# A change to a kernel

A Trainium2 kernel in raw Bass. Each change is traced through the code before it is run; then its result is given, and at the end why.

## The inputs

From the reference program:

~~~python
kernel_name = 'mk_sandwich_d1_jaxref_r8_7b3f67'
_drawn_inputs = setup_inputs
def setup_inputs(seed: int=0):
    np.random.seed(seed)
    _w = jnp.asarray
    def _L0_attn_setup():
        import jax, jax.numpy as jnp
        import numpy as np
        B, S, D, H, HD = (2, 256, 128, 16, 64)
        key = jax.random.key(seed)
        ks = jax.random.split(key, 5)
        sc = 1.0 / np.sqrt(D)
        return {'x': jax.random.normal(ks[0], (B, S, D), jnp.float32), 'Wq': jax.random.normal(ks[1], (D, H, HD), jnp.float32) * sc, 'bq': jnp.zeros((H, HD), jnp.float32), 'Wk': jax.random.normal(ks[2], (D, H, HD), jnp.float32) * sc, 'bk': jnp.zeros((H, HD), jnp.float32), 'Wv': jax.random.normal(ks[3], (D, H, HD), jnp.float32) * sc, 'bv': jnp.zeros((H, HD), jnp.float32), 'Wo': jax.random.normal(ks[4], (H, HD, D), jnp.float32) * (1.0 / np.sqrt(H * HD)), 'bo': jnp.zeros((D,), jnp.float32)}
    _L0_attn_in = _L0_attn_setup()
    def _L0_ffn_setup():
        import jax, jax.numpy as jnp
        import numpy as np
        D_MODEL, D_FF, RANK = (128, 512, 32)
        B, S = (4, 512)
        key = jax.random.key(seed)
        ks = jax.random.split(key, 7)
        return {'x': jax.random.normal(ks[0], (B, S, D_MODEL), dtype=jnp.float32), 'U1': jax.random.normal(ks[1], (D_MODEL, RANK), dtype=jnp.float32) * 0.02, 'V1': jax.random.normal(ks[2], (RANK, D_FF), dtype=jnp.float32) * 0.02, 'b1': jnp.zeros((D_FF,), dtype=jnp.float32), 'U2': jax.random.normal(ks[3], (D_FF, RANK), dtype=jnp.float32) * 0.02, 'V2': jax.random.normal(ks[4], (RANK, D_MODEL), dtype=jnp.float32) * 0.02, 'b2': jnp.zeros((D_MODEL,), dtype=jnp.float32)}
    _L0_ffn_in = _L0_ffn_setup()
    _d = {'L0_attn_x': _L0_attn_in['x'], 'L0_attn_Wq': _L0_attn_in['Wq'], 'L0_attn_bq': _L0_attn_in['bq'], 'L0_attn_Wk': _L0_attn_in['Wk'], 'L0_attn_bk': _L0_attn_in['bk'], 'L0_attn_Wv': _L0_attn_in['Wv'], 'L0_attn_bv': _L0_attn_in['bv'], 'L0_attn_Wo': _L0_attn_in['Wo'], 'L0_attn_bo': _L0_attn_in['bo'], 'L0_ffn_U1': _L0_ffn_in['U1'], 'L0_ffn_V1': _L0_ffn_in['V1'], 'L0_ffn_b1': _L0_ffn_in['b1'], 'L0_ffn_U2': _L0_ffn_in['U2'], 'L0_ffn_V2': _L0_ffn_in['V2'], 'L0_ffn_b2': _L0_ffn_in['b2']}
    _x0 = _d['L0_attn_x']
    _d['L0_attn_x'] = jax.random.normal(jax.random.fold_in(jax.random.key(seed), 1), (2, 2048, 128), dtype=_x0.dtype)
    del _x0
    return _d
def setup_inputs(seed=0):
    import zlib
    import numpy as np
    out = dict(_drawn_inputs(seed))
    spreads = {'L0_attn_bq': (0.0, 0.269),
     'L0_attn_bk': (0.0, 0.8),
     'L0_attn_bv': (0.0, 0.1),
     'L0_attn_bo': (0.0, 0.1),
     'L0_ffn_b1': (0.0, 0.408),
     'L0_ffn_b2': (0.0, 0.1)}
    factors = {'L0_ffn_U1': 8.0, 'L0_ffn_V1': 8.0, 'L0_ffn_U2': 3.36, 'L0_ffn_V2': 2.795}
    for name, (base, spread) in spreads.items():
        noise = np.random.default_rng([zlib.crc32(name.encode()), seed]).standard_normal(out[name].shape)
        drawn = base * np.exp(spread * noise) if base else spread * noise
        out[name] = jnp.asarray(drawn.astype(out[name].dtype))
    for name, factor in factors.items():
        out[name] = (out[name] * factor).astype(out[name].dtype)
    return out
~~~

## The kernel

This version passes the check below.

~~~python
import concourse.bass as bass
from concourse import mybir
from contextlib import ExitStack
F32 = mybir.dt.float32
F32R = mybir.dt.float32r
ALU = mybir.AluOpType
ACT = mybir.ActivationFunctionType
AX = mybir.AxisListType
P = 128
B, S, D = 2, 2048, 128
H, HD = 16, 64
FF, RANK = 512, 32
EPS = 1e-5
PAIRS = H // 2
T = S // P
CH = 512
NC = S // CH
TC = CH // P
STEPS = NC * T
PRING = 4
SCALE = float(HD) ** -0.5
SCORE_N = 2 * STEPS
PV_N = STEPS
MAXN = 2 * TC * NC * NC
DVE_TILES = [0, 2, 5, 8, 11, 15]
POOL_TILES = [t for t in range(T) if t not in DVE_TILES]
DVE_ADDS, POOL_ADDS = len(DVE_TILES) - 1, len(POOL_TILES) - 1
DVE_SUM_N, POOL_SUM_N = NC * DVE_ADDS, NC * POOL_ADDS
TAIL_DMA_N = NC * 2 * 16
KQ_N = 2 * NC
KQ_DMA_N = 6 * 16 * NC // 2
M_DMA_N = 2 * 16 * NC // 2
W_DMA_N = 6 * 16 // B
WO_DMA_N = 16 // B
UNIT_COUNTS = sorted({SCORE_N, PV_N, MAXN, DVE_SUM_N, POOL_SUM_N, TAIL_DMA_N, NC * 16, KQ_N, KQ_DMA_N, M_DMA_N, NC, W_DMA_N, WO_DMA_N})
K_AT = [0, 1, 2, 3]
V_AT = [8, 12, 18, 20]
Q_AT = [4, 16, 30, 44]
PAIRS_OF_MAX = TC * NC * NC
MAX_FIRST = 8
def max_step(r):
    return MAX_FIRST + r * (STEPS - MAX_FIRST) // PAIRS_OF_MAX
M_LAG = 4
M_AT = [max_step(TC * NC * (c + 1) - 1) + M_LAG for c in range(NC)]
M_LATE = M_AT[-1] - STEPS
def prep_order():
    ops = [(K_AT[c], "K", c) for c in range(NC)] + [(V_AT[c], "V", c) for c in range(NC)]
    ops += [(Q_AT[c], "Q", c) for c in range(NC)] + [(M_AT[c], "M", c) for c in range(NC - 1)]
    return sorted(ops)
PREP = prep_order()
SUM_AT, DENOM_AT, RECIP_AT, NORM_AT, WO_AT, Y_AT = 2, 3, 6, 10, 11, 12
WORK_BANKS = 4
def step_uses(st):
    c, kt = st // T, st % T
    done = (c - 1, "this") if c else (NC - 1, "before")
    uses = []
    if kt == DENOM_AT:
        uses.append(("L", *done))
    if kt == WO_AT:
        uses.append(("Wo", *done))
    uses += [(kind, pc, "next") for at_step, kind, pc in PREP if at_step == st]
    if st == M_LATE:
        uses.append(("M", NC - 1, "this"))
    pairs = [r for r in range(PAIRS_OF_MAX) if max_step(r) == st]
    return [("max", 2 * r + h, "next") for r in pairs for h in range(2)] + uses
UNIT_USES = [use for st in range(STEPS) for use in step_uses(st)]
assert len(UNIT_USES) % WORK_BANKS == 0
BANK = {(kind, n): k % WORK_BANKS for k, (kind, n, _) in enumerate(UNIT_USES)}
def build(nc, x, Wq, bq, Wk, bk, Wv, bv, Wo, bo, U1, V1, b1, U2, V2, b2, out):
    x_v = x.rearrange("b (t p) d -> p (b t) d", p=P)
    out_v = out.rearrange("b (t p) d -> p (b t) d", p=P)
    wq_v = Wq.rearrange("d (i h) k -> i d (h k)", h=2)
    wk_v = Wk.rearrange("d (i h) k -> i d (h k)", h=2)
    wv_v = Wv.rearrange("d (i h) k -> i d (h k)", h=2)
    wo_v = Wo.rearrange("(i h) k m -> i (h k) m", h=2)
    bq_v = bq.rearrange("(i h) k -> i (h k)", h=2)
    bk_v = bk.rearrange("(i h) k -> i (h k)", h=2)
    bv_v = bv.rearrange("(i h) k -> i (h k)", h=2)
    ctx = ExitStack()
    with ctx:
        def sb(name, shape, dt=F32):
            return ctx.enter_context(nc.sbuf_tensor(name, shape, dt))
        def sem(name):
            return ctx.enter_context(nc.semaphore(name))
        ident = sb("ident", [P, P])
        ones = sb("ones", [P, HD])
        xnT = sb("xnT", [P, B * S])
        y_acc = sb("y_acc", [P, B * T, D])
        w_qkv = sb("w_qkv", [P, 3, P])
        b_qk = sb("b_qk", [P, 2])
        b_v = sb("b_v", [P, P])
        w_o = sb("w_o", [P, D])
        k_dup = [sb(f"k_dup{b}", [P, 2, S], F32R) for b in range(B)]
        k_low = [sb(f"k_low{b}", [HD + 1, 2, S], F32R) for b in range(B)]
        q_split = sb("q_split", [P, 2, S], F32R)
        q_max = sb("q_max", [HD + 1, 2, S], F32R)
        v_sb = [sb(f"v_sb{b}", [P, T, P]) for b in range(B)]
        kq_f32 = sb("kq_f32", [P, 2, CH])
        k_hi = sb("k_hi", [P, 2, CH], F32R)
        k_lo = sb("k_lo", [P, 2, CH], F32R)
        q_hi = sb("q_hi", [P, 2, CH], F32R)
        q_lo = sb("q_lo", [P, 2, CH], F32R)
        probs = sb("probs", [P, PRING, 2, CH])
        dve_sum = sb("dve_sum", [P, 2, CH])
        pool_sum = sb("pool_sum", [P, 2, CH])
        sum_all = sb("sum_all", [P, 2, CH])
        denom = sb("denom", [P, CH])
        denom_col = sb("denom_col", [P, CH // HD])
        o_norm = sb("o_norm", [P, CH])
        max_part = sb("max_part", [P, 2, 2 * TC, NC])
        neg_max = sb("neg_max", [P, 2, 2 * TC])
        max_rows = sb("max_rows", [2 * TC, 2, P], F32R)
        ln_stats = sb("ln_stats", [P, 2, TC, 6])
        ln_mv = sb("ln_mv", [P, 2, TC, 2])
        ln_rstd = sb("ln_rstd", [P, 2, TC])
        ln_var = sb("ln_var", [P, 2, TC])
        minus_half = sb("minus_half", [P, TC])
        denom_dram = nc.dram_tensor("denom_scratch", (2, CH), F32, kind="Internal").ap()
        def bank(name):
            return ctx.enter_context(nc.psum_tensor(name, [P, CH], F32))
        score_ps = [bank(f"score_ps{h}") for h in range(2)]
        work = [bank(f"work{n}") for n in range(WORK_BANKS)]
        o_ps = [bank(f"o_ps{n}") for n in range(2)]
        names = """half_ready eps_added const_ready x_in0 x_in1 stats_done mv_done rstd_done xn_done xnT_ps_ready xnT_done y_init
            w_in wo_in k_ps q_ps v_ps m_ps kq_evac kq_hi_done kq_split v_done
            m_evac k_dma0 k_dma1 q_dma0 q_dma1 m_dma0 m_dma1 ones_row
            score_ready exp_done pv_done dve_sum_done pool_sum_done recip_done denom_copied col_dma scratch_dma denom_dma sum_all_done
            denom_ps_ready denom_done o_norm_done wo_ps_ready y_done max_ready max_done neg_max_done""".split()
        s = {n: sem(n) for n in names}
        k_dma, q_dma, m_dma = ([s[f"{n}_dma{j}"] for j in range(2)] for n in "kqm")
        class Pair:
            def __init__(self, eng, number, base, spare, shift=0):
                self.eng, self.number, self.base, self.spare, self.shift = eng, number, base, spare, shift
            def __add__(self, n):
                return Pair(self.eng, self.number, self.base, self.spare, self.shift + n)
            def __sub__(self, n):
                return self + -n
        def at(unit, per_unit, n):
            i, b = unit
            n += b * per_unit
            if isinstance(i, int):
                return i * B * per_unit + n
            n += i.shift * B * per_unit
            if n == 0:
                return i.base[per_unit]
            spare = i.spare.pop(0)
            i.spare.append(spare)
            i.eng.reg_add(spare, i.base[per_unit], n)
            return spare
        def number(i):
            return i if isinstance(i, int) else i.number + i.shift
        def is_first(unit):
            return isinstance(unit[0], int) and unit == (0, 0)
        def following(unit):
            i, b = unit
            return (i, 1) if b == 0 else (i + 1, 0)
        class Pe:
            def __init__(self, pe):
                self.pe = pe
                self.user = {}
            def take(self, kind, n, unit):
                bank = BANK[kind, n]
                if bank in self.user:
                    was, k, w = self.user[bank]
                    if was == "max":
                        self.pe.wait_ge(s["max_done"], at(w, MAXN, k + 1))
                    elif was in "KQ":
                        self.pe.wait_ge(s["kq_evac"], at(w, KQ_N, k + 1 + (NC if was == "Q" else 0)))
                    elif was == "V":
                        self.pe.wait_ge(s["v_done"], at(w, NC, k + 1))
                    elif was == "M":
                        self.pe.wait_ge(s["m_evac"], at(w, NC, k + 1))
                    elif was == "L":
                        self.pe.wait_ge(s["denom_copied"], at(w, NC, k + 1))
                    else:
                        self.pe.wait_ge(s["y_done"], at(w, NC, k + 1))
                self.user[bank] = (kind, n, unit)
                return work[bank]
            def project(self, v, kind, c):
                pe, b = self.pe, v[1]
                proj_ps = self.take(kind, c, v)
                cols = slice(b * S + c * CH, b * S + (c + 1) * CH)
                if kind == "K":
                    if c == 0:
                        pe.wait_ge(s["w_in"], at((v[0], 0), W_DMA_N, 6 * 16))
                    nc.tensor.matmul(proj_ps[:], w_qkv[:, 1, :], xnT[:, cols],
                                     start=True, stop=True).then_inc(s["k_ps"], 1)
                elif kind == "Q":
                    nc.tensor.matmul(proj_ps[:], w_qkv[:, 0, :], xnT[:, cols],
                                     start=True, stop=True).then_inc(s["q_ps"], 1)
                elif kind == "V":
                    for t in range(TC):
                        at0 = b * S + c * CH + t * P
                        last = nc.tensor.matmul(proj_ps[:, t * P:(t + 1) * P], xnT[:, at0:at0 + P],
                                                w_qkv[:, 2, :], start=True, stop=True)
                    last.then_inc(s["v_ps"], 1)
                else:
                    pe.wait_ge(s["neg_max_done"], at(v, NC, c + 1))
                    nc.tensor.matmul(proj_ps[0:2 * TC, 0:P], neg_max[:, c % 2, :], ident[:],
                                     start=True, stop=True).then_inc(s["m_ps"], 1)
            def max_pair(self, v, r):
                pe, b = self.pe, v[1]
                c, qt, kc = r // (TC * NC), r // NC % TC, r % NC
                if qt == 0 and kc == 0:
                    pe.wait_ge(s["kq_hi_done"], at(v, KQ_N, NC + c + 1))
                if r == 0:
                    for j in range(2):
                        pe.wait_ge(k_dma[j], at(v, KQ_DMA_N, KQ_DMA_N))
                for h in range(2):
                    max_ps = self.take("max", 2 * r + h, v)
                    rows = slice(h * HD, (h + 1) * HD)
                    nc.tensor.matmul(max_ps[:], q_hi[rows, c % 2, qt * P:(qt + 1) * P],
                                     k_dup[b][rows, h, kc * CH:(kc + 1) * CH],
                                     start=True, stop=True).then_inc(s["max_ready"], 1)
            def scores(self, u, st):
                pe, b = self.pe, u[1]
                c, kt = st // T, st % T
                cols, keys = slice(c * CH, (c + 1) * CH), slice(kt * P, (kt + 1) * P)
                if kt == 0:
                    pe.wait_ge(q_dma[c % 2], at(u, KQ_DMA_N, 6 * 16 * (c // 2 + 1)))
                    pe.wait_ge(m_dma[c % 2], at(u, M_DMA_N, 2 * 16 * (c // 2 + 1)))
                if st == 0 and is_first(u):
                    pe.wait_ge(s["ones_row"], 2)
                for h in range(2):
                    n = 2 * st + h
                    if not (is_first(u) and n < 2):
                        pe.wait_ge(s["exp_done"], at(u, SCORE_N, n - 1))
                    nc.tensor.matmul(score_ps[h][:], k_dup[b][:, h, keys], q_split[:, h, cols],
                                     start=True, stop=False)
                    nc.tensor.matmul(score_ps[h][:], k_low[b][:, h, keys], q_max[:, h, cols],
                                     start=False, stop=True).then_inc(s["score_ready"], 1)
            def values(self, u, st):
                pe, b = self.pe, u[1]
                c, kt = st // T, st % T
                if kt == 0 and not (is_first(u) and c < 2):
                    pe.wait_ge(s["o_norm_done"], at(u, NC, c - 1))
                if st == 0:
                    pe.wait_ge(s["v_done"], at(u, NC, NC))
                for h in range(2):
                    pe.wait_ge(s["exp_done"], at(u, SCORE_N, 2 * st + h + 1))
                    last = nc.tensor.matmul(o_ps[c % 2][h * HD:(h + 1) * HD, :],
                                            v_sb[b][:, kt, h * HD:(h + 1) * HD],
                                            probs[:, st % PRING, h, :],
                                            start=(kt == 0), stop=(kt == T - 1))
                last.then_inc(s["pv_done"], 1)
            def denominators(self, u, c):
                pe = self.pe
                pe.wait_ge(s["sum_all_done"], at(u, NC, c + 1))
                tail_ps = self.take("L", c, u)
                for h in range(2):
                    last = nc.tensor.matmul(tail_ps[h * HD:(h + 1) * HD, :], ones[:], sum_all[:, h, :],
                                            start=True, stop=True)
                last.then_inc(s["denom_ps_ready"], 1)
            def out_projection(self, u, c):
                pe = self.pe
                pe.wait_ge(s["o_norm_done"], at(u, NC, c + 1))
                if c == 0 and u[1] == 0:
                    pe.wait_ge(s["wo_in"], at(u, WO_DMA_N, 16))
                tail_ps = self.take("Wo", c, u)
                for t in range(TC):
                    last = nc.tensor.matmul(tail_ps[:, t * D:(t + 1) * D], o_norm[:, t * P:(t + 1) * P],
                                            w_o[:], start=True, stop=True)
                last.then_inc(s["wo_ps_ready"], 1)
            def prepare_alone(self, v):
                for _, kind, c in PREP:
                    if kind == "M":
                        continue
                    self.project(v, kind, c)
                    if kind == "Q":
                        for r in range(TC * NC * c, TC * NC * (c + 1)):
                            self.max_pair(v, r)
                        if c < NC - 1:
                            self.project(v, "M", c)
            def unit(self, u, before, last=False):
                whose = {"before": before, "this": u, "next": None if last else following(u)}
                if before is not None:
                    ended = {"this": before, "next": u}
                    for kind, n, who in UNIT_USES[-WORK_BANKS:]:
                        self.user[BANK[kind, n]] = (kind, n, ended[who])
                for st in range(STEPS):
                    self.scores(u, st)
                    uses = [(kind, n, whose[who]) for kind, n, who in step_uses(st) if whose[who] is not None]
                    pairs = [n // 2 for kind, n, _ in uses if kind == "max" and n % 2 == 0]
                    for r in pairs[:1]:
                        self.max_pair(whose["next"], r)
                    if st:
                        self.values(u, st - 1)
                    elif before is not None:
                        self.values(before, STEPS - 1)
                    for r in pairs[1:]:
                        self.max_pair(whose["next"], r)
                    for kind, n, unit in uses:
                        if kind == "L":
                            self.denominators(unit, n)
                        elif kind == "Wo":
                            self.out_projection(unit, n)
                        elif kind != "max":
                            self.project(unit, kind, n)
        def act_evac(act, v, kind, c):
            proj_ps = work[BANK[kind, c]] if kind != "V" else None
            if kind in "KQ":
                n = c + (NC if kind == "Q" else 0)
                act.wait_ge(s["k_ps" if kind == "K" else "q_ps"], at(v, NC, c + 1))
                if not (is_first(v) and n < 2):
                    act.wait_ge(s["kq_split"], at(v, KQ_N, n - 1))
                j = 1 if kind == "K" else 0
                hi = k_hi if kind == "K" else q_hi
                if not (is_first(v) and c < 2):
                    dma = k_dma if kind == "K" else q_dma
                    act.wait_ge(dma[c % 2], at(v, KQ_DMA_N, 6 * 16 * (c // 2)))
                    if kind == "Q":
                        act.wait_ge(s["max_ready"], at(v, MAXN, 2 * TC * NC * (c - 1)))
                nc.scalar.activation(hi[:, c % 2, :], proj_ps[:], ACT.Identity,
                                     bias=b_qk[:, j:j + 1]).then_inc(s["kq_hi_done"], 1)
                nc.scalar.activation(kq_f32[:, n % 2, :], proj_ps[:], ACT.Identity,
                                     bias=b_qk[:, j:j + 1]).then_inc(s["kq_evac"], 1)
            elif kind == "M":
                act.wait_ge(s["m_ps"], at(v, NC, c + 1))
                if not (is_first(v) and c < 2):
                    act.wait_ge(m_dma[c % 2], at(v, M_DMA_N, 2 * 16 * (c // 2)))
                nc.scalar.activation(max_rows[:, c % 2, :], proj_ps[0:2 * TC, 0:P],
                                     ACT.Copy).then_inc(s["m_evac"], 1)
        def act_denom(act, u, c):
            act.wait_ge(s["denom_ps_ready"], at(u, NC, c + 1))
            if not (is_first(u) and c == 0):
                act.wait_ge(s["o_norm_done"], at(u, NC, c))
            nc.scalar.activation(denom[:], work[BANK["L", c]][:], ACT.Copy).then_inc(s["denom_copied"], 1)
        def act_unit(act, u, before, last=False):
            v = following(u)
            for st in range(STEPS):
                for h in range(2):
                    act.wait_ge(s["score_ready"], at(u, SCORE_N, 2 * st + h + 1))
                    if h == 0 and not (is_first(u) and st < PRING):
                        act.wait_ge(s["pv_done"], at(u, PV_N, st - PRING + 1))
                        if st >= PRING or before is not None:
                            w, ws = (u, st - PRING) if st >= PRING else (before, st - PRING + STEPS)
                            wc, wk = ws // T, ws % T
                            if wk in DVE_TILES:
                                act.wait_ge(s["dve_sum_done"], at(w, DVE_SUM_N, wc * DVE_ADDS + max(DVE_TILES.index(wk), 1)))
                            else:
                                act.wait_ge(s["pool_sum_done"], at(w, POOL_SUM_N, wc * POOL_ADDS + max(POOL_TILES.index(wk), 1)))
                    nc.scalar.activation(probs[:, st % PRING, h, :], score_ps[h][:], ACT.Exp,
                                         scale=SCALE).then_inc(s["exp_done"], 1)
                done = (u, st // T - 1) if st >= T else (before, NC - 1)
                if done[0] is not None and st % T == DENOM_AT:
                    act_denom(act, *done)
                if not last:
                    for at_step, kind, pc in PREP:
                        if at_step == st:
                            act_evac(act, v, kind, pc)
                if st == M_LATE:
                    act_evac(act, u, "M", NC - 1)
        def dve_max(dve, v, r):
            for h in range(2):
                c, qt, kc = r // (TC * NC), r // NC % TC, r % NC
                dve.wait_ge(s["max_ready"], at(v, MAXN, 2 * r + h + 1))
                if qt == 0 and kc == 0 and h == 0 and not (is_first(v) and c < 2):
                    dve.wait_ge(s["neg_max_done"], at(v, NC, c - 1))
                nc.vector.reduce_max(max_part[:, c % 2, h * TC + qt, kc:kc + 1], work[BANK["max", 2 * r + h]][:],
                                     AX.X).then_inc(s["max_done"], 1)
        def dve_neg_max(dve, v, c):
            dve.wait_ge(s["max_done"], at(v, MAXN, 2 * TC * NC * (c + 1)))
            if not (is_first(v) and c < 2):
                dve.wait_ge(s["m_ps"], at(v, NC, c - 1))
            nc.vector.tensor_reduce(neg_max[:, c % 2, :], max_part[:, c % 2, :, :], AX.X, ALU.max,
                                    negate=True).then_inc(s["neg_max_done"], 1)
        def dve_v(dve, v, c, before_v):
            b = v[1]
            dve.wait_ge(s["v_ps"], at(v, NC, c + 1))
            if c == 0 and before_v is not None:
                dve.wait_ge(s["pv_done"], at(before_v, PV_N, PV_N))
            nc.vector.tensor_tensor(v_sb[b][:, c * TC:(c + 1) * TC, :],
                                    work[BANK["V", c]][:].rearrange("p (t n) -> p t n", t=TC),
                                    b_v[:].unsqueeze(1).to_broadcast([P, TC, P]), ALU.add).then_inc(s["v_done"], 1)
        def dve_tail(dve, u, c, kt):
            if kt == SUM_AT:
                dve.wait_ge(s["dve_sum_done"], at(u, DVE_SUM_N, (c + 1) * DVE_ADDS))
                dve.wait_ge(s["pool_sum_done"], at(u, POOL_SUM_N, (c + 1) * POOL_ADDS))
                if not (is_first(u) and c == 0):
                    dve.wait_ge(s["denom_ps_ready"], at(u, NC, c))
                nc.vector.tensor_tensor(sum_all[:], dve_sum[:], pool_sum[:], ALU.add).then_inc(s["sum_all_done"], 1)
            if kt == RECIP_AT:
                dve.wait_ge(s["col_dma"], at(u, TAIL_DMA_N, 2 * 16 * (c + 1)))
                nc.vector.reciprocal(denom_col[:], denom_col[:]).then_inc(s["recip_done"], 1)
            if kt == NORM_AT:
                dve.wait_ge(s["denom_dma"], at(u, TAIL_DMA_N, 2 * 16 * (c + 1)))
                dve.wait_ge(s["pv_done"], at(u, PV_N, (c + 1) * T))
                if not (is_first(u) and c == 0):
                    dve.wait_ge(s["wo_ps_ready"], at(u, NC, c))
                nc.vector.tensor_tensor(o_norm[:], o_ps[c % 2][:], denom[:], ALU.mult).then_inc(s["o_norm_done"], 1)
            if kt == Y_AT:
                b = u[1]
                dve.wait_ge(s["wo_ps_ready"], at(u, NC, c + 1))
                part = y_acc[:, b * T + c * TC:b * T + (c + 1) * TC, :]
                nc.vector.tensor_tensor(part, work[BANK["Wo", c]][:].rearrange("p (t n) -> p t n", t=TC), part,
                                        ALU.add).then_inc(s["y_done"], 1)
        def add_tile(eng, u, st, tiles, done, total):
            c, kt = st // T, st % T
            k, adds = tiles.index(kt), len(tiles) - 1
            if k == 0:
                return
            eng.wait_ge(s["exp_done"], at(u, SCORE_N, 2 * st + 2))
            if k == 1:
                if not (is_first(u) and c == 0):
                    eng.wait_ge(s["sum_all_done"], at(u, NC, c))
                so_far = probs[:, (st - kt + tiles[0]) % PRING, :, :]
            else:
                eng.wait_ge(done, at(u, NC * adds, c * adds + k - 1))
                so_far = total[:]
            eng.tensor_tensor(total[:], so_far, probs[:, st % PRING, :, :], ALU.add).then_inc(done, 1)
        def dve_unit(dve, u, before, last=False):
            v = following(u)
            for st in range(STEPS):
                c, kt = st // T, st % T
                if not last:
                    for r in range(PAIRS_OF_MAX):
                        if max_step(r) == st:
                            dve_max(dve, v, r)
                    for at_step, kind, pc in PREP:
                        if kind == "V" and at_step == st:
                            dve_v(dve, v, pc, before)
                        if kind == "M" and at_step - 1 == st:
                            dve_neg_max(dve, v, pc)
                if st == M_LATE - 1:
                    dve_neg_max(dve, u, NC - 1)
                if kt in (SUM_AT, RECIP_AT, NORM_AT, Y_AT):
                    done = (u, c - 1) if c else (before, NC - 1)
                    if done[0] is not None:
                        dve_tail(dve, *done, kt)
                if st and (st - 1) % T in DVE_TILES:
                    add_tile(dve, u, st - 1, DVE_TILES, s["dve_sum_done"], dve_sum)
                elif st == 0 and before is not None and T - 1 in DVE_TILES:
                    add_tile(dve, before, STEPS - 1, DVE_TILES, s["dve_sum_done"], dve_sum)
        def pool_split(pool, v, kind, c):
            n = c + (NC if kind == "Q" else 0)
            hi, lo = (k_hi, k_lo) if kind == "K" else (q_hi, q_lo)
            pool.wait_ge(s["kq_evac"], at(v, KQ_N, n + 1))
            nc.gpsimd.tensor_tensor(lo[:, c % 2, :], kq_f32[:, n % 2, :], hi[:, c % 2, :].bitcast(F32),
                                    ALU.subtract).then_inc(s["kq_split"], 1)
        def pool_unit(pool, u, before, last=False):
            v = following(u)
            for st in range(STEPS):
                kt = st % T
                if not last:
                    for at_step, kind, pc in PREP:
                        if kind in "KQ" and at_step == st:
                            pool_split(pool, v, kind, pc)
                if kt in POOL_TILES:
                    add_tile(pool, u, st, POOL_TILES, s["pool_sum_done"], pool_sum)
        def sp_weights(sp, i):
            for dst, src in ((w_qkv[:, 0, :], wq_v[i]), (w_qkv[:, 1, :], wk_v[i]), (w_qkv[:, 2, :], wv_v[i]),
                             (b_qk[:, 0:1], bq_v[i].unsqueeze(1)), (b_qk[:, 1:2], bk_v[i].unsqueeze(1)),
                             (b_v[:], bv_v[i].partition_broadcast(P))):
                sp.dma_start(dst, src).then_inc(s["w_in"], 16)
        def sp_k(sp, v, c, free_after=None):
            b = v[1]
            split, read = at(v, KQ_N, c + 1), free_after and at(free_after, SCORE_N, 0)
            sp.wait_ge(s["kq_split"], split)
            if free_after is not None:
                sp.wait_ge(s["score_ready"], read)
            cols, j = slice(c * CH, (c + 1) * CH), c % 2
            for h in range(2):
                rows = slice(h * HD, (h + 1) * HD)
                sp.dma_start(k_dup[b][0:HD, h, cols].bitcast(F32), k_hi[rows, j, :].bitcast(F32)).then_inc(k_dma[j], 16)
                sp.dma_start(k_dup[b][HD:P, h, cols].bitcast(F32), k_hi[rows, j, :].bitcast(F32)).then_inc(k_dma[j], 16)
                sp.dma_start(k_low[b][0:HD, h, cols].bitcast(F32), k_lo[rows, j, :].bitcast(F32)).then_inc(k_dma[j], 16)
        def sp_q(sp, v, c, u):
            split, read = at(v, KQ_N, NC + c + 1), u and at(u, SCORE_N, 2 * T * (c + 1))
            sp.wait_ge(s["kq_split"], split)
            if u is not None:
                sp.wait_ge(s["score_ready"], read)
            cols, j = slice(c * CH, (c + 1) * CH), c % 2
            for h in range(2):
                rows = slice(h * HD, (h + 1) * HD)
                sp.dma_start(q_split[0:HD, h, cols].bitcast(F32), q_hi[rows, j, :].bitcast(F32)).then_inc(q_dma[j], 16)
                sp.dma_start(q_split[HD:P, h, cols].bitcast(F32), q_lo[rows, j, :].bitcast(F32)).then_inc(q_dma[j], 16)
                sp.dma_start(q_max[0:HD, h, cols].bitcast(F32), q_hi[rows, j, :].bitcast(F32)).then_inc(q_dma[j], 16)
        def sp_denom(sp, u, c):
            sp.wait_ge(s["denom_copied"], at(u, NC, c + 1))
            for h in range(2):
                rows = slice(h * HD, (h + 1) * HD)
                sp.dma_start(denom_col[rows, :], denom[h * HD:h * HD + 1, :]).then_inc(s["col_dma"], 16)
            sp.wait_ge(s["recip_done"], at(u, NC, c + 1))
            sp.dma_start(denom_dram.rearrange("h (p n) -> (h p) n", p=HD), denom_col[:]).then_inc(s["scratch_dma"], 16)
            sp.wait_ge(s["scratch_dma"], at(u, NC * 16, 16 * (c + 1)))
            for h in range(2):
                sp.dma_start(denom[h * HD:(h + 1) * HD, :],
                             denom_dram[h].partition_broadcast(HD)).then_inc(s["denom_dma"], 16)
        def sp_m(sp, v, c):
            sp.wait_ge(s["m_evac"], at(v, NC, c + 1))
            for h in range(2):
                dst = q_max[HD:HD + 1, h, c * CH:(c + 1) * CH].bitcast(F32).rearrange("o (t n) -> o t n", t=TC)
                sp.dma_start(dst, max_rows[h * TC:(h + 1) * TC, c % 2, :].bitcast(F32)).then_inc(m_dma[c % 2], 16)
        def sp_unit(sp, u, before, last=False):
            v = following(u)
            if last:
                sp_m(sp, u, NC - 1)
                sp_denom(sp, before, NC - 1)
                for c in range(NC):
                    sp_denom(sp, u, c)
                return
            sp_k(sp, v, 0, free_after=None if before is None else u)
            sp_k(sp, v, 1)
            sp_m(sp, u, NC - 1)
            sp_k(sp, v, 2)
            sp_k(sp, v, 3)
            if before is not None:
                sp_denom(sp, before, NC - 1)
            if u[1] == 0 and before is not None:
                sp.wait_ge(s["wo_ps_ready"], at(u, NC, 0))
                sp.dma_start(w_o[:], wo_v[number(u[0])]).then_inc(s["wo_in"], 16)
            for c in range(NC):
                if c == NC - 1 and u[1] == 0:
                    projected, evacuated, v_done = at(v, NC, NC), at(v, KQ_N, KQ_N), at(v, NC, NC)
                    sp.wait_ge(s["q_ps"], projected)
                    sp.wait_ge(s["kq_evac"], evacuated)
                    sp.wait_ge(s["v_done"], v_done)
                    if not isinstance(u[0], int) or u[0] < PAIRS - 1:
                        sp_weights(sp, number(u[0]) + 1)
                sp_q(sp, v, c, u)
                if c < NC - 1:
                    sp_denom(sp, u, c)
                    sp_m(sp, v, c)
        def units(name, eng, unit_fn):
            unit_fn(eng, (0, 0), None)
            unit_fn(eng, (0, 1), (0, 0))
            base = {n: eng.alloc_register(f"{name}_after_{n}") for n in UNIT_COUNTS}
            spare = [eng.alloc_register(f"{name}_wait_value{k}") for k in range(4)]
            for n, r in base.items():
                eng.reg_mov(r, B * n)
            with eng.Fori(1, PAIRS - 1) as number:
                i = Pair(eng, number, base, spare)
                unit_fn(eng, (i, 0), (i - 1, 1))
                unit_fn(eng, (i, 1), (i, 0))
                for n, r in base.items():
                    eng.reg_add(r, r, B * n)
            n = PAIRS - 1
            unit_fn(eng, (n, 0), (n - 1, 1))
            unit_fn(eng, (n, 1), (n, 0), last=True)
        NG = B * NC
        end = at((PAIRS - 1, B - 1), NC, NC)
        xg = sb("xg", [P, 2, TC, D])
        xn = probs[:].rearrange("p r h n -> p r (h n)")[:, :, 0:CH].rearrange("p r (t d) -> p r t d", t=TC)
        f_names = """f_ep1 f_ep2 f_ep3 ffn_w_in g_in0 g_in1 f_st1 f_mv1 f_rs1 f_yn f_x1 f_st2 f_mv2 f_rs2 f_xn f_xT_ps f_xT f_p_ps f_p
            f_h_ps f_h f_q_ps f_q f_z_ps f_z f_st3 f_mv3 f_rs3 f_zn f_out out_dma0 out_dma1""".split()
        f = {n: sem(n) for n in f_names}
        g_in = [f["g_in0"], f["g_in1"]]
        out_dma = [f["out_dma0"], f["out_dma1"]]
        v1 = probs[0:RANK, 2, 0, :]
        u1 = probs[:, 2, 1, 0:RANK]
        b1c = probs[:, 2, 1, RANK:RANK + FF // P]
        u2 = probs[:, 2, 1, P:2 * P].rearrange("p (f r) -> p f r", f=FF // P)
        v2 = probs[0:RANK, 3, 0, 0:D]
        b2r = probs[:, 3, 1, 0:D]
        hT = v_sb[0][:].rearrange("p t n -> p (t n)").rearrange("p (f n) -> p f n", f=FF // P)
        x1 = v_sb[1][:].rearrange("p t n -> p (t n)").rearrange("p (r t d) -> p r t d", r=4, t=TC)
        xnT2 = [dve_sum[:, j, :] for j in range(2)]
        pT = [pool_sum[0:RANK, j, :] for j in range(2)]
        qT = [sum_all[0:RANK, j, :] for j in range(2)]
        z = [kq_f32[:, j, :].rearrange("p (t d) -> p t d", t=TC) for j in range(2)]
        block = ctx.enter_context(nc.Block())
        @block.sync
        def _(sp):
            for g in range(NG):
                if g >= 2:
                    sp.wait_ge(s["xn_done"], TC * (g - 1))
                sp.dma_start(xg[:, g % 2], x_v[:, g * TC:(g + 1) * TC, :]).then_inc(s[f"x_in{g % 2}"], 16)
                if g == 1:
                    sp_weights(sp, 0)
                    sp.dma_start(w_o[:], wo_v[0]).then_inc(s["wo_in"], 16)
                    sp.dma_start(y_acc[:, 0, :], bo.partition_broadcast(P)).then_inc(s["y_init"], 16)
            first = (0, 0)
            for c in range(NC):
                sp_k(sp, first, c)
            for c in range(NC):
                sp_q(sp, first, c, None)
                if c < NC - 1:
                    sp_m(sp, first, c)
            units("sp", sp, sp_unit)
            u = (PAIRS - 1, B - 1)
            sp.wait_ge(s["pv_done"], at(u, PV_N, PV_N))
            sp.wait_ge(s["sum_all_done"], at(u, NC, NC))
            for dst, src in ((u1, U1), (v1, V1), (b1c, b1.rearrange("(f p) -> p f", p=P)),
                             (u2, U2.rearrange("(f p) r -> p f r", p=P)), (v2, V2),
                             (b2r, b2.partition_broadcast(P))):
                sp.dma_start(dst, src, allow_slow_non_contiguous=dst is b1c).then_inc(f["ffn_w_in"], 16)
            for g in range(NG + 1):
                if g < NG:
                    if g >= 2:
                        sp.wait_ge(f["f_x1"], g - 1)
                    sp.dma_start(xg[:, g % 2], x_v[:, g * TC:(g + 1) * TC, :]).then_inc(g_in[g % 2], 16)
                if g >= 1:
                    sp.wait_ge(f["f_out"], g)
                    sp.dma_start(out_v[:, (g - 1) * TC:g * TC, :], z[(g - 1) % 2]).then_inc(out_dma[(g - 1) % 2], 16)
            for j in range(2):
                sp.wait_ge(out_dma[j], 16 * (NG // 2))
        @block.gpsimd
        def _(pool):
            def inverse_deviation(slot, mv_ready, added, rstd_ready, n):
                pool.wait_ge(mv_ready, n + 1)
                nc.gpsimd.tensor_scalar(ln_var[:, slot, :], ln_mv[:, slot, :, 1], EPS, None, ALU.add).then_inc(added, 1)
                pool.wait_ge(added, n + 1)
                nc.gpsimd.tensor_tensor(ln_rstd[:, slot, :], ln_var[:, slot, :], minus_half[:],
                                        ALU.pow).then_inc(rstd_ready, 1)
            nc.gpsimd.memset(minus_half[:], -0.5).then_inc(s["half_ready"], 1)
            pool.wait_ge(s["half_ready"], 1)
            nc.gpsimd.memset(ident[:], 0.0).then_inc(s["const_ready"], 1)
            pool.wait_ge(s["const_ready"], 1)
            nc.gpsimd.affine_select(out=ident[:], in_=ident[:], compare_op=ALU.not_equal, fill=1.0, base=0,
                                    pattern=[[-1, P]], channel_multiplier=1).then_inc(s["const_ready"], 1)
            nc.gpsimd.memset(ones[:], 1.0).then_inc(s["const_ready"], 1)
            pool.wait_ge(s["const_ready"], 3)
            for b in range(B):
                if b:
                    pool.wait_ge(s["ones_row"], b)
                nc.gpsimd.memset(k_low[b][HD:HD + 1, :, :].bitcast(F32), 1.0).then_inc(s["ones_row"], 1)
            pool.wait_ge(s["ones_row"], B)
            for g in range(NG):
                inverse_deviation(g % 2, s["mv_done"], s["eps_added"], s["rstd_done"], g)
            for c in range(NC):
                pool_split(pool, (0, 0), "K", c)
            for c in range(NC):
                pool_split(pool, (0, 0), "Q", c)
            units("pool", pool, pool_unit)
            for g in range(NG + 1):
                if g < NG:
                    inverse_deviation(0, f["f_mv1"], f["f_ep1"], f["f_rs1"], g)
                    inverse_deviation(0, f["f_mv2"], f["f_ep2"], f["f_rs2"], g)
                if g >= 1:
                    inverse_deviation(1, f["f_mv3"], f["f_ep3"], f["f_rs3"], g - 1)
        @block.scalar
        def _(act):
            for g in range(NG):
                act.wait_ge(s["xnT_ps_ready"], g + 1)
                nc.scalar.activation(xnT[:, g * CH:(g + 1) * CH], o_ps[g % 2][:], ACT.Copy).then_inc(s["xnT_done"], 1)
            first = (0, 0)
            for _, kind, c in PREP:
                if kind in "KQ":
                    act_evac(act, first, kind, c)
                if kind == "Q" and c < NC - 1:
                    act_evac(act, first, "M", c)
            units("act", act, act_unit)
            act_denom(act, (PAIRS - 1, B - 1), NC - 1)
            for g in range(NG):
                j = g % 2
                act.wait_ge(f["f_xT_ps"], g + 1)
                if g >= 2:
                    act.wait_ge(f["f_p_ps"], g - 1)
                nc.scalar.activation(xnT2[j], score_ps[0][:], ACT.Copy).then_inc(f["f_xT"], 1)
                act.wait_ge(f["f_p_ps"], g + 1)
                if g >= 2:
                    act.wait_ge(f["f_h_ps"], (g - 1) * (FF // P))
                nc.scalar.activation(pT[j], score_ps[1][0:RANK, :], ACT.Copy).then_inc(f["f_p"], 1)
                if g == 0:
                    act.wait_ge(f["ffn_w_in"], 6 * 16)
                for k in range(FF // P):
                    act.wait_ge(f["f_h_ps"], g * (FF // P) + k + 1)
                    if g >= 1 and k == 0:
                        act.wait_ge(f["f_q_ps"], g)
                    nc.scalar.activation(hT[:, k, :], (work[:2] + o_ps)[k][:], ACT.Gelu_apprx_tanh,
                                         bias=b1c[:, k:k + 1]).then_inc(f["f_h"], 1)
                act.wait_ge(f["f_q_ps"], g + 1)
                if g >= 2:
                    act.wait_ge(f["f_z_ps"], g - 1)
                nc.scalar.activation(qT[j], work[2][0:RANK, :], ACT.Copy).then_inc(f["f_q"], 1)
        @block.vector
        def _(dve):
            ln_count = {}
            def layer_norm(tiles, outs, slot, S1, S2, S3, SO, n):
                for t in range(TC):
                    ins = nc.vector.bn_stats(ln_stats[:, slot, t, :], tiles[t])
                ins.then_inc(S1, 1)
                dve.wait_ge(S1, n + 1)
                for t in range(TC):
                    ins = nc.vector.bn_aggr(ln_mv[:, slot, t, :], ln_stats[:, slot, t, :])
                ins.then_inc(S2, 1)
                dve.wait_ge(S2, n + 1)
                dve.wait_ge(S3, n + 1)
                for t in range(TC):
                    ins = nc.vector.tensor_scalar(outs[t], tiles[t], ln_mv[:, slot, t, 0:1],
                                                  ln_rstd[:, slot, t:t + 1], ALU.subtract, ALU.mult)
                    ins.then_inc(SO, 1)
            for g in range(NG):
                j = g % 2
                dve.wait_ge(s[f"x_in{j}"], 16 * (g // 2 + 1))
                if g >= 2:
                    dve.wait_ge(s["xnT_ps_ready"], g - 1)
                layer_norm([xg[:, j, t, :] for t in range(TC)], [xn[:, j, t, :] for t in range(TC)], j,
                           s["stats_done"], s["mv_done"], s["rstd_done"], s["xn_done"], g)
            dve.wait_ge(s["y_init"], 16)
            nc.vector.tensor_copy(y_acc[:, 1:B * T, :], y_acc[:, 0:1, :].to_broadcast([P, B * T - 1, D])).then_inc(s["y_init"], 16)
            first = (0, 0)
            for _, kind, c in PREP:
                if kind == "V":
                    dve_v(dve, first, c, None)
                if kind == "Q":
                    for r in range(TC * NC * c, TC * NC * (c + 1)):
                        dve_max(dve, first, r)
                    if c < NC - 1:
                        dve_neg_max(dve, first, c)
            units("dve", dve, dve_unit)
            u = (PAIRS - 1, B - 1)
            add_tile(dve, u, STEPS - 1, DVE_TILES, s["dve_sum_done"], dve_sum)
            dve_tail(dve, u, NC - 1, SUM_AT)
            dve_tail(dve, u, NC - 1, RECIP_AT)
            dve_tail(dve, u, NC - 1, NORM_AT)
            dve_tail(dve, u, NC - 1, Y_AT)
            dve.wait_ge(s["y_done"], end)
            for g in range(NG + 1):
                if g < NG:
                    j = g % 2
                    yt = y_acc[:, g * TC:(g + 1) * TC, :]
                    layer_norm([yt[:, t, :] for t in range(TC)], [yt[:, t, :] for t in range(TC)], 0,
                               f["f_st1"], f["f_mv1"], f["f_rs1"], f["f_yn"], g)
                    dve.wait_ge(f["f_yn"], TC * (g + 1))
                    dve.wait_ge(g_in[j], 16 * (g // 2 + 1))
                    nc.vector.tensor_tensor(x1[:, g % 4], yt, xg[:, j], ALU.add).then_inc(f["f_x1"], 1)
                    dve.wait_ge(f["f_x1"], g + 1)
                    if g >= 2:
                        dve.wait_ge(f["f_xT_ps"], g - 1)
                    layer_norm([x1[:, g % 4, t, :] for t in range(TC)], [xn[:, j, t, :] for t in range(TC)], 0,
                               f["f_st2"], f["f_mv2"], f["f_rs2"], f["f_xn"], g)
                if g >= 1:
                    e = g - 1
                    j = e % 2
                    dve.wait_ge(f["f_z_ps"], e + 1)
                    if e == 0:
                        dve.wait_ge(f["ffn_w_in"], 6 * 16)
                    if e >= 2:
                        dve.wait_ge(out_dma[j], 16 * (e // 2))
                    nc.vector.tensor_tensor(z[j], work[3][:].rearrange("p (t d) -> p t d", t=TC),
                                            b2r.unsqueeze(1).to_broadcast([P, TC, D]), ALU.add).then_inc(f["f_z"], 1)
                    dve.wait_ge(f["f_z"], e + 1)
                    layer_norm([z[j][:, t, :] for t in range(TC)], [z[j][:, t, :] for t in range(TC)], 1,
                               f["f_st3"], f["f_mv3"], f["f_rs3"], f["f_zn"], e)
                    dve.wait_ge(f["f_zn"], TC * (e + 1))
                    nc.vector.tensor_tensor(z[j], z[j], x1[:, e % 4], ALU.add).then_inc(f["f_out"], 1)
        @block.tensor
        def _(pe):
            pe.wait_ge(s["const_ready"], 3)
            for g in range(NG):
                pe.wait_ge(s["xn_done"], TC * (g + 1))
                if g >= 2:
                    pe.wait_ge(s["xnT_done"], g - 1)
                for t in range(TC):
                    last = nc.tensor.transpose(o_ps[g % 2][:, t * P:(t + 1) * P], xn[:, g % 2, t, :], ident[:])
                last.then_inc(s["xnT_ps_ready"], 1)
            pe.wait_ge(s["xnT_done"], NG)
            me = Pe(pe)
            me.prepare_alone((0, 0))
            units("pe", pe, lambda _, u, before, last=False: me.unit(u, before, last))
            u = (PAIRS - 1, B - 1)
            me.values(u, STEPS - 1)
            me.denominators(u, NC - 1)
            me.out_projection(u, NC - 1)
            pe.wait_ge(f["ffn_w_in"], 6 * 16)
            for g in range(NG):
                j = g % 2
                pe.wait_ge(f["f_xn"], TC * (g + 1))
                if g >= 1:
                    pe.wait_ge(f["f_xT"], g)
                for t in range(TC):
                    last = nc.tensor.transpose(score_ps[0][:, t * P:(t + 1) * P], xn[:, j, t, :], ident[:])
                last.then_inc(f["f_xT_ps"], 1)
                pe.wait_ge(f["f_xT"], g + 1)
                if g >= 1:
                    pe.wait_ge(f["f_p"], g)
                nc.tensor.matmul(score_ps[1][0:RANK, :], u1, xnT2[j], start=True, stop=True).then_inc(f["f_p_ps"], 1)
                pe.wait_ge(f["f_p"], g + 1)
                for k in range(FF // P):
                    if g >= 1:
                        pe.wait_ge(f["f_h"], (g - 1) * (FF // P) + k + 1)
                    nc.tensor.matmul((work[:2] + o_ps)[k][:], v1[:, k * P:(k + 1) * P], pT[j],
                                     start=True, stop=True).then_inc(f["f_h_ps"], 1)
                if g >= 1:
                    pe.wait_ge(f["f_q"], g)
                for k in range(FF // P):
                    pe.wait_ge(f["f_h"], g * (FF // P) + k + 1)
                    last = nc.tensor.matmul(work[2][0:RANK, :], u2[:, k, :], hT[:, k, :],
                                            start=(k == 0), stop=(k == FF // P - 1))
                last.then_inc(f["f_q_ps"], 1)
                pe.wait_ge(f["f_q"], g + 1)
                if g >= 1:
                    pe.wait_ge(f["f_z"], g)
                else:
                    pe.wait_ge(s["y_done"], end)
                for t in range(TC):
                    last = nc.tensor.matmul(work[3][:, t * D:(t + 1) * D], qT[j][:, t * P:(t + 1) * P], v2,
                                            start=True, stop=True)
                last.then_inc(f["f_z_ps"], 1)
_INS = ['L0_attn_x', 'L0_attn_Wq', 'L0_attn_bq', 'L0_attn_Wk', 'L0_attn_bk', 'L0_attn_Wv', 'L0_attn_bv',
        'L0_attn_Wo', 'L0_attn_bo', 'L0_ffn_U1', 'L0_ffn_V1', 'L0_ffn_b1', 'L0_ffn_U2', 'L0_ffn_V2', 'L0_ffn_b2']
def kernel(**inputs):
    import numpy as _np
    import concourse.bacc as _bacc
    from concourse import mybir as _mybir
    from concourse.bass_utils import run_bass_kernel_spmd as _run
    nc = _bacc.Bacc("TRN2", target_bir_lowering=False, num_devices=1)
    arrays, args = {}, []
    for name in _INS:
        a = _np.ascontiguousarray(inputs[name])
        arrays[f"in_{name}"] = a
        args.append(nc.dram_tensor(f"in_{name}", a.shape, _mybir.dt.from_np(a.dtype), kind="ExternalInput").ap())
    x = arrays["in_L0_attn_x"]
    args.append(nc.dram_tensor("block_out", x.shape, _mybir.dt.from_np(x.dtype), kind="ExternalOutput").ap())
    build(nc, *args)
    return _run(nc, [arrays], core_ids=[0]).results[0]["block_out"]
~~~

## The check

Each version is built for the chip and then run in the instruction-level simulator with its race detector on. The run must end, and the outputs must be finite and agree with the reference within bounds. A version can fail by a data race, a semaphore race, a deadlock, NaN or inf, wrong values, a read of memory that it has not written, or a refusal by the build. The simulator fills memory that was never written with NaN and refuses most reads of bytes that still belong to an earlier tile.

## Change 1, to the kernel above

~~~diff
--- before.py
+++ after.py
@@ -33,11 +33,11 @@
 W_DMA_N = 6 * 16 // B
 WO_DMA_N = 16 // B
 UNIT_COUNTS = sorted({SCORE_N, PV_N, MAXN, DVE_SUM_N, POOL_SUM_N, TAIL_DMA_N, NC * 16, KQ_N, KQ_DMA_N, M_DMA_N, NC, W_DMA_N, WO_DMA_N})
-K_AT = [0, 1, 2, 3]
+K_AT = [0, 2, 5, 7]
 V_AT = [8, 12, 18, 20]
 Q_AT = [4, 16, 30, 44]
 PAIRS_OF_MAX = TC * NC * NC
-MAX_FIRST = 8
+MAX_FIRST = 10
 def max_step(r):
     return MAX_FIRST + r * (STEPS - MAX_FIRST) // PAIRS_OF_MAX
 M_LAG = 4
~~~

### Trace

1. The diff, line by line.
 - `K_AT` becomes [0, 2, 5, 7]. It feeds `PREP`, `UNIT_USES` and `BANK`, and so the K projections, `k_ps`, `kq_hi_done`, `kq_evac`, `kq_split`, `k_dma` and the four work banks.
 - `MAX_FIRST` becomes 10. It feeds `max_step`, `M_AT` and `M_LATE`, and so the max pairs, the M projections and their banks.

2. `max_step(r)` is now 10 + r*54//64.
 - r=0 gives 10; r=15 gives 10+12=22; r=31 gives 36; r=47 gives 49; r=63 gives 10+53=63. All lie below STEPS=64, so every pair is still issued inside a unit.
 - `M_AT` is [26, 40, 53, 67] and `M_LATE` is 3, which is unchanged by value (the old r=63 also gave 63).

3. Does the module still import? `UNIT_USES` holds 128 max uses, 16 of K, V, Q and M, 4 of L and 4 of Wo, 152 in all. 152 % 4 = 0, so the assert holds. No shapes or tensors change, so no space question arises.

4. Sorted `PREP` is now K0@0, K1@2, Q0@4, K2@5, K3@7, V0@8, V1@12, Q1@16, V2@18, V3@20, M0@26, Q2@30, M1@40, Q3@44, M2@53. Before, all four K came ahead of Q0; now Q0 sits between K1 and K2. Banks at the start: K0→0, K1→1, L3→2, M3→3, Q0→0, K2→1, K3→2, V0→3, and max 0 and 1→0 and 1. Does any counter depend on K0 to K3 preceding Q0?

5. Several do.
 - `act_evac` numbers a chunk by `n = c + (NC if kind == "Q" else 0)`, so Q0 has n=4, and it runs `act.wait_ge(s["kq_split"], at(v, KQ_N, n - 1))`, skipped only for n < 2 in the first unit. For Q0 of unit (0, 0) the wait is `kq_split` ≥ 3.
 - `pool_split` waits `kq_evac` ≥ n+1.
 - `max_pair` at r=0 waits `kq_hi_done` ≥ NC+0+1 = 5, and both `k_dma` semaphores at KQ_DMA_N = 192.

6. The first unit's ACT stream iterates `for _, kind, c in PREP`.
 - K0: n=0, no split wait; it raises `kq_hi_done` to 1 and `kq_evac` to 1.
 - K1: n=1, no split wait; both reach 2.
 - Q0: `q_ps` ≥ 1 can be met, because PE's `take` for Q0 finds K0 in bank 0 and needs only `kq_evac` ≥ 1. Then it needs `kq_split` ≥ 3.

7. Who raises `kq_split`? Only `pool_split`. The first unit's Pool stream was not moved by the diff: `for c in range(NC): pool_split(pool, (0, 0), "K", c)`, then the Q loop.
 - K0 waits `kq_evac` ≥ 1, giving `kq_split`=1.
 - K1 waits for 2, giving 2.
 - K2 waits `kq_evac` ≥ 3.
 The third `kq_evac` increment would come from Q0's second activation on ACT, which stands behind the `kq_split` ≥ 3 wait. ACT needs Pool's third split and Pool needs ACT's third evacuation: a closed cycle.

8. Can anything else supply either count? `kq_evac` is incremented only in `act_evac`, `kq_split` only in `pool_split`, and each is one in-order instruction stream. The architecture page of the Trainium skill says each engine has its own instruction stream and program counter and that engines meet only through semaphores. No other increment exists, so no timing breaks the cycle.

9. PE independently stalls. `prepare_alone` issues K0, K1, Q0 and then all 16 pairs of c=0 before `project` for K2. Pair 0 needs `kq_hi_done` ≥ 5, while at most K0, K1 and Q0 could have raised it to 3. It also needs 192 on each `k_dma`, which requires `sp_k` for c=2 and 3, whose `kq_split` waits are 3 and 4. K2's projection lies behind that wait on PE, which makes a second cycle.

10. Could a race or a bad value surface before the stall? Up to Q0 the work is mostly layer norm, transposes and weight loads, plus K0 and K1. K0 and K1 write `kq_f32` slots 0 and 1 and `k_hi` slots 0 and 1; Pool reads them after `kq_evac` 1 and 2; `sp_k` copies them after `kq_split` 1 and 2. Q0's overwrite of `kq_f32` slot 0 never issues. PE's Q0 matmul into bank 0 follows `kq_evac` ≥ 1, which is after ACT's second read of K0. Nothing unordered appears there.

11. Ranking: both cycles hold on every schedule and lie in the first unit's preparation, before any score matmul. Misattributed K and Q counts in later units are never reached. The forecast is a deadlock, with ACT at `kq_split` ≥ 3, Pool at `kq_evac` ≥ 3 and PE at `kq_hi_done` ≥ 5.

Verdict before the run: it deadlocks (chance of passing: 2 in 100).

### Result

The version deadlocked.

~~~text
DeadlockException: Deadlock detected!
simulate(): machine quiescent with 30 timeline(s) still parked — deadlock:
  core 0 I-1947: parked on SemWait { wait: SyncWait { sync_type: semaphore, id: 120, ant_name: Some("kq_split"), wait_mode: sem_ge_imm, wait_value: Some(3), wait_reg: None }, receive_overhead_ns: 8 }
  core 0 I-5527: parked on SemWait { wait: SyncWait { sync_type: semaphore, id: 146, ant_name: Some("max_ready"), wait_mode: sem_ge_imm, wait_value: Some(1), wait_reg: None }, receive_overhead_ns: 7 }
[cut]
~~~

## Trying a fix

Steps 6 to 9 found it: I-1947 at `kq_split` 3 is ACT's Q0, and I-5527 at `max_ready` 1 is likely DVE's first maximum; the rest is cut. The new `K_AT` broke K-before-Q numbering; delaying Q0 restores it and keeps the spread.

~~~diff
--- before.py
+++ after.py
@@ -36,5 +36,5 @@
 K_AT = [0, 2, 5, 7]
 V_AT = [8, 12, 18, 20]
-Q_AT = [4, 16, 30, 44]
+Q_AT = [8, 16, 30, 44]
 PAIRS_OF_MAX = TC * NC * NC
 MAX_FIRST = 10
~~~

Q0 at step 8 follows K3 at 7 and precedes the maxima at 10, so every K and Q count again follows issue order. Banks move: Q0 follows L in bank 2, V0 follows M3 in bank 3. DVE's reciprocal at step 6 now awaits K3's copies, but no step through 7 needs it. Steps 12, 28, 44 and 60 take at most three banks after Wo, so `y_done` closes no cycle. A missed bank order is the remaining risk. Chance of passing: 90 in 100.

The patched version passed the check.

The run confirms that the deadlock is gone and the check passes; the patched version was not run on a chip. The patch cures the fault. It keeps `K_AT` and `MAX_FIRST` and gives up Q0's slot at step 4, so Q0 lies nearer the maxima. Lowering K2 and K3 below 4 would also put every K before Q0, but takes back most of the spread; that was not run.

"is ACT's Q0" is unproven: `sp_k` for c=2 waits for the same count. "now awaits K3's copies" is too strong: `sp_denom` followed `sp_k(sp, v, 3)` before the change too, and waits for no completion of those copies, only for their issue. What is new is that K3 is projected at step 7, after the reciprocal's step 6.

## Why change 1 failed

The rule is in the code: the counts assume that every K precedes Q0. `n = c + (NC if kind == "Q" else 0)` numbers all K chunks first, and Pool's first-unit loops split in that order. Before the change, K at 0 to 3 preceded Q at 4, and that protected these lines.

A chip would hang too, since no other instruction raises these counts; the Trainium skill's page on debugging hangs names unsatisfiable semaphore waits as a cause. A chip was not run.

The trace in hindsight. The forecast was right. Steps 6 and 7 decided it, and step 9 holds as well: its second cycle is absent from the patched version, where K3 at 7 precedes Q0 at 8. The visible message settles that a wait for the third split was never met; which engine's wait was printed, and the Pool and PE waits, follow at most from the code, as the message is cut.

To carry over. When a schedule list is changed, compare the order it now gives with every counter that numbers chunks by kind, such as `n = c + (NC if kind == "Q" else 0)`, and with any engine whose order is a separate fixed loop.
